# A constant offset of one on seven semaphores of the second (attention) phase: one extra increment by each owning engine, and the matching wait values

A Trainium2 kernel in raw Bass, reviewed for correctness before it was run.

## The reference

~~~python
import numpy as np
import jax
import jax.numpy as jnp
def _softmax(x, axis=-1):
    return jax.nn.softmax(x, axis=axis)
def _gelu(x):
    return jax.nn.gelu(x, approximate=True)
def _silu(x):
    return jax.nn.silu(x)
def _sigmoid(x):
    return jax.nn.sigmoid(x)
def _layernorm(x, axis=-1, eps=1e-5):
    m = jnp.mean(x, axis=axis, keepdims=True)
    v = jnp.var(x, axis=axis, keepdims=True)
    return (x - m) / jnp.sqrt(v + eps)
def _scatter_add(tgt, idx, src, axis=0):
    return tgt.at[idx].add(src)
def _segment_sum(src, seg, n):
    return jax.ops.segment_sum(src, seg, n)
kernel_name = 'mk_conv_seq_d2_conv_nchw512_80eca2'
def setup_inputs(seed: int = 0):
    np.random.seed(seed)
    _w = jnp.asarray
    def _rec_inputs():
        import jax
        import jax.numpy as jnp
        _gk = jax.random.key(seed)
        x = -0.0002928 + 1 * jax.random.normal(jax.random.fold_in(_gk, 1), (8, 512, 32, 32), jnp.float32)
        return x
    x = _rec_inputs()
    def _L0_conv_setup():
        import jax, jax.numpy as jnp
        import numpy as np
        B, C, H, W = (8, 512, 32, 32)
        HEADS = 8
        EPS = 1e-05
        def conv1x1(X, Wt, b):
            return jnp.einsum('co,bohw->bchw', Wt, X) + b[None, :, None, None]
        key = jax.random.key(seed)
        ks = jax.random.split(key, 9)
        s = 0.02
        f32 = jnp.float32
        return {'X': jax.random.normal(ks[0], (B, C, H, W), f32), 'Wq': jax.random.normal(ks[1], (C, C), f32) * s, 'bq': jnp.zeros((C,), f32), 'Wk': jax.random.normal(ks[2], (C, C), f32) * s, 'bk': jnp.zeros((C,), f32), 'Wv': jax.random.normal(ks[3], (C, C), f32) * s, 'bv': jnp.zeros((C,), f32), 'Wo': jax.random.normal(ks[4], (C, C), f32) * s, 'bo': jnp.zeros((C,), f32), 'gamma': jnp.ones((C,), f32), 'beta': jnp.zeros((C,), f32)}
    _L0_conv_all = _L0_conv_setup()
    _L0_conv_in = {k: v for k, v in _L0_conv_all.items() if k in ('Wq', 'bq', 'Wk', 'bk', 'Wv', 'bv', 'Wo', 'bo', 'gamma', 'beta', )}
    del _L0_conv_all
    def _L1_conv_setup():
        import jax, jax.numpy as jnp
        import numpy as np
        B, C, H, W = (8, 512, 32, 32)
        NUM_HEADS = 8
        NUM_GROUPS = 32
        EPS = 1e-05
        def _group_norm(x, gamma, beta):
            b, c, l = x.shape
            xg = x.reshape(b, NUM_GROUPS, c // NUM_GROUPS * l)
            mean = jnp.mean(xg, axis=-1, keepdims=True)
            var = jnp.var(xg, axis=-1, keepdims=True)
            xn = ((xg - mean) * jax.lax.rsqrt(var + EPS)).reshape(b, c, l)
            return xn * gamma[None, :, None] + beta[None, :, None]
        key = jax.random.key(seed)
        ks = jax.random.split(key, 7)
        x = jax.random.normal(ks[0], (B, C, H, W), dtype=jnp.float32)
        gamma = jnp.ones((C,), dtype=jnp.float32)
        beta = jnp.zeros((C,), dtype=jnp.float32)
        w_qkv = jax.random.normal(ks[1], (3 * C, C), dtype=jnp.float32) * (1.0 / np.sqrt(C))
        b_qkv = jax.random.normal(ks[2], (3 * C,), dtype=jnp.float32) * 0.01
        w_proj = jax.random.normal(ks[3], (C, C), dtype=jnp.float32) * (1.0 / np.sqrt(C))
        b_proj = jax.random.normal(ks[4], (C,), dtype=jnp.float32) * 0.01
        return {'x': x, 'gamma': gamma, 'beta': beta, 'w_qkv': w_qkv, 'b_qkv': b_qkv, 'w_proj': w_proj, 'b_proj': b_proj}
    _L1_conv_all = _L1_conv_setup()
    _L1_conv_in = {k: v for k, v in _L1_conv_all.items() if k in ('gamma', 'beta', 'w_qkv', 'b_qkv', 'w_proj', 'b_proj', )}
    del _L1_conv_all
    return {
        "x": x,
        "L0_conv_Wq": _L0_conv_in["Wq"],
        "L0_conv_bq": _L0_conv_in["bq"],
        "L0_conv_Wk": _L0_conv_in["Wk"],
        "L0_conv_bk": _L0_conv_in["bk"],
        "L0_conv_Wv": _L0_conv_in["Wv"],
        "L0_conv_bv": _L0_conv_in["bv"],
        "L0_conv_Wo": _L0_conv_in["Wo"],
        "L0_conv_bo": _L0_conv_in["bo"],
        "L0_conv_gamma": _L0_conv_in["gamma"],
        "L0_conv_beta": _L0_conv_in["beta"],
        "L1_conv_gamma": _L1_conv_in["gamma"],
        "L1_conv_beta": _L1_conv_in["beta"],
        "L1_conv_w_qkv": _L1_conv_in["w_qkv"],
        "L1_conv_b_qkv": _L1_conv_in["b_qkv"],
        "L1_conv_w_proj": _L1_conv_in["w_proj"],
        "L1_conv_b_proj": _L1_conv_in["b_proj"],
    }
def reference(x, L0_conv_Wq, L0_conv_bq, L0_conv_Wk, L0_conv_bk, L0_conv_Wv, L0_conv_bv, L0_conv_Wo, L0_conv_bo, L0_conv_gamma, L0_conv_beta, L1_conv_gamma, L1_conv_beta, L1_conv_w_qkv, L1_conv_b_qkv, L1_conv_w_proj, L1_conv_b_proj):
    import jax
    import jax.numpy as jnp
    def _L0_conv_ref(X, Wq, bq, Wk, bk, Wv, bv, Wo, bo, gamma, beta):
        import jax, jax.numpy as jnp
        import numpy as np
        B, C, H, W = (8, 512, 32, 32)
        HEADS = 8
        EPS = 1e-05
        def conv1x1(X, Wt, b):
            return jnp.einsum('co,bohw->bchw', Wt, X) + b[None, :, None, None]
        b, c, h, w = X.shape
        d = c // HEADS
        n = h * w
        K = conv1x1(X, Wq, bq).reshape(b, HEADS, d, n)
        Q = conv1x1(X, Wk, bk).reshape(b, HEADS, d, n)
        V = conv1x1(X, Wv, bv).reshape(b, HEADS, d, n)
        M = jnp.einsum('bhmn,bhen->bhme', K, V)
        Out = jnp.einsum('bhme,bhmn->bhen', M, Q)
        Out = Out.reshape(b, c, h, w)
        Out = conv1x1(Out, Wo, bo) + X
        mean = Out.mean(axis=(0, 2, 3), keepdims=True)
        var = Out.var(axis=(0, 2, 3), keepdims=True)
        Out = (Out - mean) * jax.lax.rsqrt(var + EPS)
        return Out * gamma[None, :, None, None] + beta[None, :, None, None]
    def _L1_conv_ref(x, gamma, beta, w_qkv, b_qkv, w_proj, b_proj):
        import jax, jax.numpy as jnp
        import numpy as np
        B, C, H, W = (8, 512, 32, 32)
        NUM_HEADS = 8
        NUM_GROUPS = 32
        EPS = 1e-05
        def _group_norm(x, gamma, beta):
            b, c, l = x.shape
            xg = x.reshape(b, NUM_GROUPS, c // NUM_GROUPS * l)
            mean = jnp.mean(xg, axis=-1, keepdims=True)
            var = jnp.var(xg, axis=-1, keepdims=True)
            xn = ((xg - mean) * jax.lax.rsqrt(var + EPS)).reshape(b, c, l)
            return xn * gamma[None, :, None] + beta[None, :, None]
        b, c, h, w = x.shape
        L = h * w
        xf = x.reshape(b, c, L)
        xn = _group_norm(xf, gamma, beta)
        qkv = jnp.einsum('oc,bcl->bol', w_qkv, xn) + b_qkv[None, :, None]
        ch = c // NUM_HEADS
        q, k, v = jnp.split(qkv, 3, axis=1)
        bh = b * NUM_HEADS
        q = q.reshape(bh, ch, L)
        k = k.reshape(bh, ch, L)
        v = v.reshape(bh, ch, L)
        scale = 1.0 / np.sqrt(np.sqrt(ch))
        weight = jnp.einsum('bct,bcs->bts', q * scale, k * scale)
        weight = jax.nn.softmax(weight.astype(jnp.float32), axis=-1).astype(q.dtype)
        a = jnp.einsum('bts,bcs->bct', weight, v)
        hid = a.reshape(b, c, L)
        hid = jnp.einsum('oc,bcl->bol', w_proj, hid) + b_proj[None, :, None]
        return (xf + hid).reshape(b, c, h, w)
    def _gn(v, G=32, eps=1e-5):
        B_, C_, H_, W_ = v.shape
        g = v.reshape(B_, G, C_ // G, H_, W_)
        m = jnp.mean(g, axis=(2, 3, 4), keepdims=True)
        s = jnp.var(g, axis=(2, 3, 4), keepdims=True)
        return ((g - m) / jnp.sqrt(s + eps)).reshape(v.shape)
    def _ln_c(v, eps=1e-6):
        m = jnp.mean(v, axis=1, keepdims=True)
        s = jnp.var(v, axis=1, keepdims=True)
        return (v - m) / jnp.sqrt(s + eps)
    def _ln_t(v, eps=1e-5):
        m = jnp.mean(v, axis=-1, keepdims=True)
        s = jnp.var(v, axis=-1, keepdims=True)
        return (v - m) / jnp.sqrt(s + eps)
    def _to_tokens(v):
        B_, C_, H_, W_ = v.shape
        return v.reshape(B_, C_, H_ * W_).transpose(0, 2, 1)
    def _from_tokens(t, like):
        B_, C_, H_, W_ = like.shape
        return t.transpose(0, 2, 1).reshape(B_, C_, H_, W_)
    x = _L0_conv_ref(x, L0_conv_Wq, L0_conv_bq, L0_conv_Wk, L0_conv_bk, L0_conv_Wv, L0_conv_bv, L0_conv_Wo, L0_conv_bo, L0_conv_gamma, L0_conv_beta)
    x = _L1_conv_ref(x, L1_conv_gamma, L1_conv_beta, L1_conv_w_qkv, L1_conv_b_qkv, L1_conv_w_proj, L1_conv_b_proj)
    return x
_drawn_inputs = setup_inputs
def setup_inputs(seed=0):
    import zlib
    import numpy as np
    out = dict(_drawn_inputs(seed))
    spreads = {'L0_conv_bq': (0.0, 0.1),
     'L0_conv_bk': (0.0, 0.1),
     'L0_conv_bv': (0.0, 0.1),
     'L0_conv_bo': (0.0, 0.8),
     'L0_conv_gamma': (1.0, 0.2),
     'L0_conv_beta': (0.0, 0.1),
     'L1_conv_gamma': (1.0, 0.2),
     'L1_conv_beta': (0.0, 0.1)}
    factors = {'L1_conv_b_qkv': 6.138, 'L1_conv_b_proj': 6.26}
    for name, (base, spread) in spreads.items():
        noise = np.random.default_rng([zlib.crc32(name.encode()), seed]).standard_normal(out[name].shape)
        drawn = base * np.exp(spread * noise) if base else spread * noise
        out[name] = jnp.asarray(drawn.astype(out[name].dtype))
    for name, factor in factors.items():
        out[name] = (out[name] * factor).astype(out[name].dtype)
    return out
~~~

## The kernel before

This version passed the check below.

Parts that the change does not touch are left out, as marked.

~~~python
from contextlib import ExitStack
import numpy as np
import concourse.bass as bass
from concourse import mybir
F32 = mybir.dt.float32
F32R = mybir.dt.float32r
BF16 = mybir.dt.bfloat16
ALU = mybir.AluOpType
ACT = mybir.ActivationFunctionType
AX_X = mybir.AxisListType.X
B, C, N = 8, 512, 1024
P = 128
HEADS = 8
D = C // HEADS
CT = C // P
NT = N // P
HALF = 512
NH = N // HALF
GROUPS = 32
GC = C // GROUPS
EPS = 1e-5
GRAN = 16
HI, LO = 0, 1
THREE = ((HI, HI), (HI, LO), (LO, HI))
# ... lines 25 to 39 left out
def build(nc, x, wq_t, wv_t, wk, wo_t, bq0, bv0, bk0, bo0, gamma0, beta0, gamma1, beta1, w1, bqkv1, bproj1, out):
    y_dram = nc.dram_tensor("y_dram", [B, C, N], F32).ap()
    w1_dram = nc.dram_tensor("w1_dram", [GRAN, P, 2, CT, P], F32R).ap()
# ... lines 43 to 49 left out
    with ExitStack() as ctx:
        def sb(name, shape, dt):
            return ctx.enter_context(nc.sbuf_tensor(name, shape, dt))
        def sem(name):
            return ctx.enter_context(nc.semaphore(name))
        R_SIZE, A_SIZE = 152 * 256, 50 * 256
# ... lines 56 to 89 left out
        SMALL = 720
# ... lines 91 to 111 left out
        psum = [ctx.enter_context(nc.psum_tensor(f"psum{i}", [P, 2, HALF], F32)) for i in range(4)]
# ... lines 113 to 158 left out
        scores_full = sem("scores_full")
        probs_ready = sem("probs_ready")
        pv_done = sem("pv_done")
        sum_step = sem("sum_step")
        o_ready = sem("o_ready")
        o_normed = sem("o_normed")
        hid_hi_done = sem("hid_hi_done")
        hid_lo_done = sem("hid_lo_done")
        res_loaded = sem("res_loaded")
        res_scaled = sem("res_scaled")
        out_stored = sem("out_stored")
        block = ctx.enter_context(nc.Block())
        KV, U0, A0, RING0 = 2 * NT, 2 * NT, 2 * NT + CT, 2 * NT + 2 * CT
        FREE0 = KV + CT
        def ring_bank(t):
            return bank(4 + t % 4)
        PAIRS = CT
        QK, SMAX, SUMS = 2 * NH, 2 * NT * NH, NH
        WORK0 = QK + SMAX + 1 + NT
        WORK = PAIRS * (QK + SMAX + 1 + SUMS) + NT + CT * NH
        assert WORK % 2 == 0
        NEXT = QK + SMAX + 1
        def qk_used(b, p):
            return b * WORK + (WORK0 + p * (NEXT + SUMS) + QK)
        def sums_used(b, p, last):
            if p == 0:
                return b * WORK + (WORK0 - CT * NH - (NT - 4))
            return b * WORK + (WORK0 + p * (NEXT + SUMS) + (0 if last and p == PAIRS - 1 else 1))
        def proj_used(b, t, last):
            return b * WORK + (WORK0 + WORK - CT * NH - (NEXT + NT if last else 0) + t)
        SCALE = 1.0 / float(np.sqrt(D))
        class Tally:
            def __init__(self):
                self.base, self.n, self.started = 0, 0, False
            def start(self, b):
                self.base, self.n, self.started = b * WORK, WORK0, True
            def next(self):
                self.n += 1
                return self.base + self.n, bank(6 + self.n % 2)
            def upto(self, n=0):
                return self.base + self.n - n
        @block.sync
        def _(sp):
            weights = (wq_t, wv_t, wk, wo_t)
            for w in range(2):
                sp.dma_start(w32[:, w], rows(weights[w])).then_inc(w_loaded[w], 16)
            for h in range(NH):
                sp.dma_start(x32[:, :, h * HALF:(h + 1) * HALF], x_v[0, :, :, h * HALF:(h + 1) * HALF]).then_inc(x_loaded[h], 16)
            for i, (to, of) in enumerate((
                    (bias_rows[:, 0], bq0.rearrange("(a n) -> a n", a=1).to_broadcast([P, C])),
                    (bias_rows[:, 1], bv0.rearrange("(a n) -> a n", a=1).to_broadcast([P, C])))):
                sp.dma_start(to, of).then_inc(consts_loaded, 16)
            for to, of in ((bo_c, bo0), (bk_c, bk0), (g0_c, gamma0), (b0_c, beta0), (g1_c, gamma1), (b1_c, beta1),
                           (bp_c, bproj1), (bqkv_c, bqkv1)):
                with nc.allow_non_contiguous_dma(reason="a bias column, 2 KB in all"):
                    sp.dma_start(to, column(of)).then_inc(consts_loaded, 16)
            for w in range(2, 4):
                sp.wait_ge(w_lo_done, w - 1)
                sp.dma_start(w32[:, w % 2], rows(weights[w])).then_inc(w_loaded[w % 2], 16)
            with sp.Fori(0, B - 1) as b:
                for h in range(NH):
                    sp.wait_ge(x_lo_done, b * NH + h + 1)
                    cols = slice(h * HALF, (h + 1) * HALF)
                    sp.dma_start(x32[:, :, cols], x_v[b + 1, :, :, cols]).then_inc(x_loaded[h], 16)
                for h in range(NH):
                    sp.wait_ge(y_ready, b * NH * CT + (h + 1) * CT)
                    sp.dma_start(y_v[b, :, :, h * HALF:(h + 1) * HALF], y32[:, h]).then_inc(y_stored[h], 16)
            for h in range(NH):
                sp.wait_ge(y_ready, (B - 1) * NH * CT + (h + 1) * CT)
                sp.dma_start(y_v[B - 1, :, :, h * HALF:(h + 1) * HALF], y32[:, h]).then_inc(y_stored[h], 16)
            for h in range(NH):
                sp.wait_ge(y_stored[h], 16 * B)
            sp.wait_ge(gran_stored, GRAN * 16)
            def pieces(first, n):
                return f(w1_dram[first:first + n].rearrange("g p a j m -> p g (a j m)"))
            def load_stream(slot, first):
                sp.dma_start(f(w_s[:, slot].rearrange("p g a j m -> p g (a j m)")), pieces(first, 2)).then_inc(ws_loaded[slot], 16)
            def load_y(b, us_):
                for u in us_:
                    if u >= 2:
                        sp.wait_ge(xn_lo_done, b * NH * CT + u - 1)
                    src = y_v[b, :, u // NH, u % NH * HALF:(u % NH + 1) * HALF]
                    sp.dma_start(y_half[:, u % 2], src).then_inc(y_half_loaded[u % 2], 16)
            load_stream(1, 0)
            load_y(0, range(NH * CT))
            sp.dma_start(f(w_v1.rearrange("p g a j m -> p g (a j m)")), pieces(3 * CT, CT)).then_inc(wv1_loaded, 16)
            load_stream(0, 2)
            sp.wait_ge(work_full, QK)
            load_stream(1, 4)
            def batch1(b, last):
                sp.wait_ge(work_full, qk_used(b, 0))
                load_stream(0, 6)
                sp.wait_ge(work_full, qk_used(b, 1))
                load_stream(1, 10 if last else 0)
                if not last:
                    load_y(b + 1, range(2))
                sp.wait_ge(work_full, qk_used(b, 2))
                load_stream(0, 8)
                if not last:
                    load_y(b + 1, range(2, NH * CT))
                    sp.wait_ge(work_full, qk_used(b, 3))
                    load_stream(1, 10)
                sp.wait_ge(pv_done, (b + 1) * PAIRS * NT)
                sp.wait_ge(sum_step, (b + 1) * PAIRS * 2 * (NT - 1))
                sp.dma_start(res32, y_v[b]).then_inc(res_loaded, 16)
                for o in range(CT):
                    sp.wait_ge(work_free, proj_used(b, (o + 1) * NH, last))
                    sp.dma_start(out_v[b, :, o], res32[:, o]).then_inc(out_stored, 16)
                    if not last and o % 2:
                        load_stream(o // 2, 2 + o // 2 * 2)
            with sp.Fori(0, B - 1) as b:
                batch1(b, False)
            batch1(B - 1, True)
            sp.wait_ge(out_stored, B * CT * 16)
        @block.gpsimd
        def _(pool):
            pool.memset(eye_wide, 0.0).then_inc(pool_step, 1)
            pool.memset(eye, 0.0).then_inc(pool_step, 1)
            pool.memset(mask[:, :, :], 0.0).then_inc(pool_step, 1)
            pool.memset(group_avg, 1.0 / GC).then_inc(pool_step, 1)
            pool.memset(ones64, 1.0).then_inc(pool_step, 1)
            pool.memset(f(ms), 0.0).then_inc(pool_step, 1)
            pool.wait_ge(pool_step, 6)
            mid = eye_wide[:, C - P:C]
            pool.affine_select(out=mid, in_=mid, compare_op=ALU.not_equal, fill=1.0, base=0,
                               pattern=[[-1, P]], channel_multiplier=1).then_inc(pool_step, 1)
            pool.wait_ge(pool_step, 7)
            pool.affine_select(out=eye, in_=eye, compare_op=ALU.not_equal, fill=1.0, base=0,
                               pattern=[[-1, P]], channel_multiplier=1).then_inc(pool_step, 1)
            for h in range(2):
                pool.wait_ge(pool_step, 8 + h)
                pool.affine_select(out=mask[32 * h:32 * h + 32, :, :], in_=mask[32 * h:32 * h + 32, :, :],
                                   compare_op=ALU.not_equal, fill=-1.0, base=0,
                                   pattern=[[-1, NT], [0, P]], channel_multiplier=1).then_inc(pool_step, 1)
            blocks = group_avg.rearrange("p (g c) -> p g c", c=GC)
            pool.wait_ge(pool_step, 10)
            pool.affine_select(out=blocks, in_=blocks, compare_op=ALU.is_ge, fill=0.0, base=0,
                               pattern=[[-GC, P // GC], [0, GC]], channel_multiplier=1).then_inc(pool_step, 1)
            pool.wait_ge(pool_step, 11)
            pool.affine_select(out=blocks, in_=blocks, compare_op=ALU.is_ge, fill=0.0, base=GC - 1,
                               pattern=[[GC, P // GC], [0, GC]], channel_multiplier=-1).then_inc(pool_step, 1)
            pool.wait_ge(pool_step, 12)
            pool.sem_inc(consts_ready, 1)
            with pool.Fori(0, GRAN) as g:
                pool.wait_ge(gran_stored, g * 16)
                pool.dma_start(gran32, w1[g]).then_inc(gran_loaded, 16)
                pool.wait_ge(gran_loaded, g * 16 + 16)
                pool.tensor_tensor(gran_s[:, HI], gran32, ones64[:, 0:1].unsqueeze(1).to_broadcast([P, CT, P]), ALU.mult).then_inc(gran_split, 1)
                pool.wait_ge(gran_split, g * 2 + 1)
                pool.tensor_tensor(gran_s[:, LO], gran32, f(gran_s[:, HI]), ALU.subtract).then_inc(gran_split, 1)
                pool.wait_ge(gran_split, g * 2 + 2)
                pool.dma_start(w1_dram[g], gran_s).then_inc(gran_stored, 16)
            pool.wait_ge(gran_stored, GRAN * 16)
            pool.wait_ge(y_full, B * NH * CT)
            n = 0
            for h in range(2):
                pad = slice(D - h * D, 2 * D - h * D)
                pick = slice(D - h * D, D - h * D + NT)
                for to, value in ((q_b[pad, h], 0.0), (k_b[pad, 0, h], 0.0), (k_b[pad, 1, h], 0.0),
                                  (k_b[pick, 0, h], 1.0), (k_b[pick, 1, h], 1.0)):
                    if n:
                        pool.wait_ge(pads_ready, n)
                    pool.memset(f(to), value).then_inc(pads_ready, 1)
                    n += 1
            def batch1(b, last):
                for p in range(PAIRS):
                    for i in range(1, NT):
                        for h in range(2):
                            if i == 1 and h == 0:
                                pool.wait_ge(work_full, sums_used(b, p, last))
                            pool.wait_ge(probs_ready, b * PAIRS * 2 * NT + p * 2 * NT + 2 * i + h + 1)
                            pool.wait_ge(sum_step, b * PAIRS * 2 * (NT - 1) + p * 2 * (NT - 1) + 2 * (i - 1) + h)
                            pool.tensor_tensor(p_sum[:, h], probs[:, 0, h] if i == 1 else p_sum[:, h],
                                               probs[:, i % 2, h], ALU.add).then_inc(sum_step, 1)
            with pool.Fori(0, B - 1) as b:
                batch1(b, False)
            batch1(B - 1, True)
        @block.scalar
        def _(act):
            for w, to in enumerate((w_q, w_v)):
                act.wait_ge(w_loaded[w], 16)
                act.activation(to[:, HI], w32[:, w], ACT.Copy).then_inc(w_hi_done, 1)
            def later_weights():
                for w, to in ((2, w_k), (3, w_o)):
                    act.wait_ge(w_loaded[w % 2], 32)
                    act.activation(to[:, HI], w32[:, w % 2], ACT.Copy).then_inc(w_hi_done, 1)
            def batch(b, first):
                for h in range(NH):
                    cols = slice(h * HALF, (h + 1) * HALF)
                    act.wait_ge(x_loaded[h], b * 16 + 16)
                    if not first:
                        act.wait_ge(y_full, b * NH * CT - CT * (NH - 1 - h))
                    act.activation(xs[:, HI, :, cols], x32[:, :, cols], ACT.Copy).then_inc(x_hi_done, 1)
                if first:
                    later_weights()
                for t in range(KV):
                    act.wait_ge(ring_free, b * FREE0 + t + 1)
                    if t // 2 < 2:
                        act.wait_ge(m_full, b * CT)
                    else:
                        act.wait_ge(kv_used, b * (NT - 1) + t // 2 - 1)
                    act.activation((ks, vs)[t % 2][:, t // 2 % 2, HI], kv32[:, t % 2], ACT.Copy).then_inc(hi_done, 1)
# ... lines 361 to 377 left out
            def norm_half(b, u):
                j, cols = u // NH, slice(u % NH * HALF, (u % NH + 1) * HALF)
                act.wait_ge(xn_made, b * NH * CT + u + 1)
                act.activation(xn[:, HI, j, cols], y_half[:, u % 2], ACT.Copy).then_inc(xn_hi_done, 1)
            def qk_hi(b, pair, par, i, count):
                n, ps = work.next()
                act.wait_ge(work_full, n)
                of_k, cols = i // 2, slice(i % 2 * HALF, (i % 2 + 1) * HALF)
                bias = bqkv_c[:, of_k * CT + pair:of_k * CT + pair + 1]
                to = (q_a, k_a)[of_k]
                for h in range(2):
                    rows_ = slice(h * D, h * D + D)
                    act.activation(to[rows_, par, h, cols], ps[rows_, :], ACT.Identity, bias=bias[rows_]).then_inc(qk_hi_done, 1)
                if of_k:
                    act.wait_ge(qk_hi_done, 2 * (count + i + 1))
                    for h in range(2):
                        rows_, others = slice(h * D, h * D + D), slice(D - h * D, 2 * D - h * D)
                        act.activation(k_a[others, par, h, cols], f(k_a[rows_, par, h, cols]), ACT.Copy).then_inc(k_twice, 1)
            def q_b_hi(par):
                for h in range(2):
                    rows_ = slice(h * D, h * D + D)
                    act.activation(q_b[rows_, h], f(q_a[rows_, par, h]), ACT.Copy).then_inc(q_b_ready, 1)
            def hid_hi(b, pair, h):
                cols = slice(h * HALF, (h + 1) * HALF)
                act.wait_ge(o_normed, b * PAIRS * NH + pair * NH + h + 1)
                act.activation(hid[:, HI, pair, cols], o32[:, cols], ACT.Identity,
                               bias=bqkv_c[:, 2 * CT + pair:2 * CT + pair + 1]).then_inc(hid_hi_done, 1)
            for i, (v, root) in enumerate(((bn_var, bn_scale), (gn_in, gn_tmp))):
                act.wait_ge(var_ready, i + 1)
                act.activation(root, v, ACT.Sqrt).then_inc(root_ready, 1)
            act.wait_ge(norm_ready, 1)
            for u in range(NH * CT):
                norm_half(0, u)
            for i in range(QK):
                qk_hi(0, 0, 0, i, 0)
            q_b_hi(0)
            def batch1(b, last):
                work.start(b)
                for p in range(PAIRS):
                    more = p < PAIRS - 1 or not last
                    par, pairs = (p + 1) % 2, b * PAIRS + p
                    for i in range(NT):
                        for h in range(2):
                            act.wait_ge(scores_full, pairs * 2 * NT + 2 * i + h + 1)
                            if h == 0 and i >= 2:
                                act.wait_ge(pv_done, pairs * NT + i - 1)
                            if i >= 2:
                                act.wait_ge(sum_step, pairs * 2 * (NT - 1) + 2 * (max(i - 2, 1) - 1) + h + 1)
                            elif p == 0 and i == 0 and h == 0:
                                act.wait_ge(sum_step, pairs * 2 * (NT - 1))
                                act.wait_ge(pv_done, pairs * NT)
                                act.wait_ge(out_stored, b * CT * 16)
                            elif p:
                                act.wait_ge(sum_step, pairs * 2 * (NT - 1) - 2 * (1 - i) - 1 + h)
                            act.activation(probs[:, i % 2, h], psum[h][:, :, :].rearrange("p a n -> p (a n)"), ACT.Exp,
                                           scale=SCALE).then_inc(probs_ready, 1)
                        if p and i < 2:
                            work.next()
                        if p and 1 <= i < 3:
                            hid_hi(b, p - 1, i - 1)
                        if more and i < QK:
                            qk_hi(b, (p + 1) % PAIRS, par, i, (pairs + 1) * QK)
                        if more and i >= QK:
                            for _ in range(SMAX // (NT - QK)):
                                work.next()
                        if p == 2 and not last and i >= QK:
                            if i == QK:
                                act.wait_ge(work_full, qk_used(b, 2))
                            for u in range(2 * (i - QK), 2 * (i - QK) + 2):
                                norm_half(b + 1, u)
                    if more:
                        work.next()
                        q_b_hi(par)
                    act.wait_ge(hid_lo_done, pairs * NH)
                    act.wait_ge(pv_done, (pairs + 1) * NT)
                    act.activation(o32, psum[2][:, :, :].rearrange("p a n -> p (a n)"), ACT.Copy).then_inc(o_ready, 1)
                for h in range(NH):
                    hid_hi(b, PAIRS - 1, h)
                act.wait_ge(res_loaded, (b + 1) * 16)
                for o in range(CT):
                    act.activation(res32[:, o], res32[:, o], ACT.Identity, scale=bn_scale[:, o:o + 1],
                                   bias=res_bias[:, o:o + 1]).then_inc(res_scaled, 1)
            with act.Fori(0, B - 1) as b:
                batch1(b, False)
            batch1(B - 1, True)
        @block.vector
        def _(dve):
            def split_w(w, to):
                dve.wait_ge(w_hi_done, w + 1)
                dve.tensor_tensor(to[:, LO], w32[:, w % 2], f(to[:, HI]), ALU.subtract).then_inc(w_lo_done, 1)
            split_w(0, w_q)
            split_w(1, w_v)
            dve.wait_ge(consts_loaded, 10 * 16)
            dve.tensor_copy(bk_s[:, :, HI], bk_c).then_inc(dve_step, 1)
            dve.wait_ge(dve_step, 1)
            dve.tensor_tensor(bk_s[:, :, LO], bk_c, f(bk_s[:, :, HI]), ALU.subtract).then_inc(dve_step, 1)
            dve.wait_ge(consts_ready, 1)
            FIRST, STEPS = 2, 4 * CT // 2 + 1
            def batch(b, first):
# ... lines 477 to 488 left out
                for t in range(KV):
                    dve.wait_ge(ring_full, b * RING0 + t + 1)
                    dve.wait_ge(lo_done, b * RING0 + max(0, t - 1))
                    dve.tensor_tensor(kv32[:, t % 2], ring_bank(t), bias_rows[:, t % 2], ALU.add).then_inc(ring_free, 1)
                    if t:
# ... lines 494 to 515 left out
                for g in range(CT):
                    dve.wait_ge(ring_full, b * RING0 + A0 + g + 1)
                    dve.wait_ge(lo_done, b * RING0 + A0 + max(0, g - 1))
                    dve.tensor_tensor(kv32[:, g % 2], ring_bank(A0 + g), eye_wide[:, C - P - g * P:2 * C - P - g * P],
                                      ALU.add).then_inc(ring_free, 1)
# ... lines 521 to 529 left out
                for h in range(NH):
                    for o in range(CT):
                        dve.wait_ge(y_ready, b * NH * CT + h * CT + o + 1)
                        if first:
                            to = stats[:, o, h, :]
                        else:
                            to = stats[:, o, bass.ds(b * NH + h, 1), :].rearrange("p a k -> p (a k)")
                        dve.bn_stats(to, y32[:, h, o]).then_inc(y_counted, 1)
# ... lines 538 to 593 left out
            def norm_lo(b, u):
                j, cols = u // NH, slice(u % NH * HALF, (u % NH + 1) * HALF)
                dve.wait_ge(xn_hi_done, b * NH * CT + u + 1)
                dve.tensor_tensor(xn[:, LO, j, cols], y_half[:, u % 2], f(xn[:, HI, j, cols]), ALU.subtract).then_inc(xn_lo_done, 1)
            def qk_lo(pair, par, i, count):
                n, ps = work.next()
                dve.wait_ge(qk_hi_done, 2 * (count + i + 1))
                of_k, cols = i // 2, slice(i % 2 * HALF, (i % 2 + 1) * HALF)
                bias = bqkv_c[:, of_k * CT + pair:of_k * CT + pair + 1]
                for h in range(2):
                    rows_, others = slice(h * D, h * D + D), slice(D - h * D, 2 * D - h * D)
                    to = k_b[rows_, par, h, cols] if of_k else q_a[others, par, h, cols]
                    ins = dve.scalar_tensor_tensor(out=to, in0=ps[rows_, :], scalar=bias[rows_],
                                                   in1=f((q_a, k_a)[of_k][rows_, par, h, cols]),
                                                   op0=ALU.add, op1=ALU.subtract)
                ins.then_inc(work_free, 1)
            def max_tile(t):
                n, ps = work.next()
                h, tile, half = t // (NT * NH), t // NH % NT, t % NH
                dve.wait_ge(work_full, n)
                dve.reduce_max(max2[:, h, tile, half:half + 1], ps, AX_X).then_inc(work_free, 1)
            def max_join():
                dve.wait_ge(work_free, work.upto())
                dve.tensor_tensor(max_cols[:, 0:2, 0:NT], max2[:, :, :, 0], max2[:, :, :, 1], ALU.max).then_inc(max_ready, 1)
            def max_rows(pairs):
                n, ps = work.next()
                dve.wait_ge(work_full, n)
                dve.wait_ge(scores_full, pairs * 2 * NT)
                for h in range(2):
                    of = ps[32 * h:32 * h + NT, 0:P].unsqueeze(1).to_broadcast([NT, NT, P])
                    to = q_b[D - h * D:D - h * D + NT, h].rearrange("p (j t) -> p j t", j=NT)
                    ins = dve.tensor_tensor(to, of, mask[32 * h:32 * h + NT, :, :], ALU.mult)
                ins.then_inc(work_free, 1)
            def v_tile(b, i):
                n, ps = work.next()
                dve.wait_ge(work_full, n)
                if i == 0:
                    dve.wait_ge(pv_done, b * PAIRS * NT)
                dve.tensor_copy(v_t[:, i], ps).then_inc(work_free, 1)
            def normalise(b, pair, h):
                n, ps = work.next()
                cols, halves = slice(h * HALF, (h + 1) * HALF), b * PAIRS * NH + pair * NH + h
                dve.wait_ge(work_full, n)
                dve.wait_ge(o_normed, halves)
                dve.reciprocal(recip, ps).then_inc(work_free, 1)
                if h == 0:
                    dve.wait_ge(o_ready, b * PAIRS + pair + 1)
                dve.wait_ge(work_free, n)
                dve.tensor_tensor(o32[:, cols], o32[:, cols], recip, ALU.mult).then_inc(o_normed, 1)
            def hid_lo(b, pair, h):
                cols = slice(h * HALF, (h + 1) * HALF)
                dve.wait_ge(hid_hi_done, b * PAIRS * NH + pair * NH + h + 1)
                dve.scalar_tensor_tensor(out=hid[:, LO, pair, cols], in0=o32[:, cols],
                                         scalar=bqkv_c[:, 2 * CT + pair:2 * CT + pair + 1],
                                         in1=f(hid[:, HI, pair, cols]), op0=ALU.add, op1=ALU.subtract).then_inc(hid_lo_done, 1)
            dve.wait_ge(pads_ready, 10)
            dve.wait_ge(norm_ready, 1)
            norm(0, 0)
            for u in range(1, NH * CT + 1):
                if u < NH * CT:
                    norm(0, u)
                norm_lo(0, u - 1)
            for i in range(QK):
                qk_lo(0, 0, i, 0)
            for t in range(SMAX):
                max_tile(t)
            max_join()
            max_rows(0)
            for i in range(NT):
                v_tile(0, i)
            def batch1(b, last):
                work.start(b)
                for p in range(PAIRS):
                    more = p < PAIRS - 1 or not last
                    par, pairs = (p + 1) % 2, b * PAIRS + p
                    for i in range(NT):
                        if p and i < 2:
                            normalise(b, p - 1, i)
                        if more and i < QK:
                            qk_lo((p + 1) % PAIRS, par, i, (pairs + 1) * QK)
# ... lines 674 to 705 left out
        def _(pe):
# ... lines 707 to 710 left out
            def batch(b, first):
# ... lines 712 to 727 left out
                for n in range(NT):
                    if n % (NT // NH) == 0:
                        pe.wait_ge(x_lo_done, b * NH + n // (NT // NH) + 1)
                    for which, w in enumerate((w_q, w_v)):
                        t = 2 * n + which
                        pe.wait_ge(ring_free, b * FREE0 + max(0, t - 3))
                        product(ring_bank(t), [(xs[:, i, j, n * P:(n + 1) * P], w[:, k, j])
                                               for j in range(CT) for i, k in THREE]).then_inc(ring_full, 1)
# ... lines 736 to 768 left out
                pe.matmul(bank(6 + i)[:, 0:CT * B], group_avg, of.rearrange("p j b -> p (j b)"),
                          start=True, stop=True).then_inc(gn_averaged, 1)
            work = Tally()
            def next_tile():
                n, ps = work.next()
                if work.started or work.n > 2:
                    pe.wait_ge(work_free, n - 2)
                return ps
            def qk_tile(slot, i):
                piece, cols = i // 2, slice(i % 2 * HALF, (i % 2 + 1) * HALF)
                product(next_tile(), [(w_s[:, slot, piece, w, j], xn[:, m, j, cols])
                                      for j in range(CT) for w, m in THREE]).then_inc(work_full, 1)
            def max_tile(par, t):
                h, tile, half = t // (NT * NH), t // NH % NT, t % NH
                pe.matmul(next_tile(), q_a[:, par, h, tile * P:(tile + 1) * P],
                          k_a[:, par, h, half * HALF:(half + 1) * HALF], start=True, stop=True).then_inc(work_full, 1)
            def max_turn(pairs):
                pe.wait_ge(max_ready, pairs + 1)
                pe.transpose(next_tile()[:, 0:P], max_cols.rearrange("p h t -> p (h t)"), eye).then_inc(work_full, 1)
            def v_tile(i):
                product(next_tile(), [(xn[:, m, j, i * P:(i + 1) * P], w_v1[:, :, w, j])
                                      for j in range(CT) for w, m in THREE]).then_inc(work_full, 1)
            def scores(pairs, par, i):
                for h in range(2):
                    pe.wait_ge(probs_ready, pairs * 2 * NT + 2 * max(i - 1, 0) + (h + 1 if i else 0))
                    keys = slice(i * P, (i + 1) * P)
                    for first, (k, q) in ((True, (k_a[:, par, h, keys], q_a[:, par, h])), (False, (k_b[:, par, h, keys], q_b[:, h]))):
                        for half in range(NH):
                            last = pe.matmul(psum[h][:, half], k, q[:, half * HALF:(half + 1) * HALF], start=first, stop=not first)
                    last.then_inc(scores_full, 1)
            def weigh(b, p, i):
                pairs = b * PAIRS + p
                pe.wait_ge(probs_ready, pairs * 2 * NT + 2 * i + 2)
                if i == 0:
                    pe.wait_ge(o_ready, pairs)
                for half in range(NH):
                    for h in range(2):
                        head = slice((2 * p + h) * D, (2 * p + h + 1) * D)
                        last = pe.matmul(psum[2][h * D:(h + 1) * D, half], v_t[:, i, head],
                                         probs[:, i % 2, h, half * HALF:(half + 1) * HALF], start=(i == 0), stop=(i == NT - 1))
                last.then_inc(pv_done, 1)
            def sums(pairs, half):
                ps = next_tile()
                pe.wait_ge(sum_step, (pairs + 1) * 2 * (NT - 1))
                for h in range(2):
                    last = pe.matmul(ps[h * D:(h + 1) * D, :], ones64, p_sum[:, h, half * HALF:(half + 1) * HALF],
                                     start=True, stop=True)
                last.then_inc(work_full, 1)
            pe.wait_ge(xn_lo_done, NH * CT)
            pe.wait_ge(ws_loaded[1], 16)
            for i in range(QK):
                qk_tile(1, i)
            pe.wait_ge(k_twice, QK)
            pe.wait_ge(work_free, QK)
            for t in range(SMAX):
                max_tile(0, t)
            max_turn(0)
            pe.wait_ge(wv1_loaded, 16)
            for i in range(NT):
                v_tile(i)
            pe.wait_ge(work_free, WORK0)
            def batch1(b, last):
                work.start(b)
                loads = b * ((PAIRS + 2) // 2)
                for p in range(PAIRS):
                    more = p < PAIRS - 1 or not last
                    par, pairs = p % 2, b * PAIRS + p
                    for i in range(NT):
                        if i == 0:
                            pe.wait_ge(q_b_ready, 2 * pairs + 2)
                            pe.wait_ge(work_free, work.upto())
                        scores(pairs, par, i)
                        if p and i < 2:
                            sums(pairs - 1, i)
                        if i:
                            weigh(b, p, i - 1)
                        if more and i < QK:
                            if i == 0:
                                slot = p % 2
                                pe.wait_ge(ws_loaded[slot], (loads + p // 2 + 1 + slot) * 16)
                                if p == PAIRS - 1:
                                    pe.wait_ge(xn_lo_done, (b + 2) * NH * CT)
                            qk_tile(slot, i)
                        if more and i >= QK:
                            if i == QK:
                                pe.wait_ge(work_free, work.upto())
                                pe.wait_ge(k_twice, (pairs + 2) * QK)
                            for t in range(SMAX // (NT - QK)):
                                max_tile(1 - par, (i - QK) * (SMAX // (NT - QK)) + t)
                    if more:
                        max_turn(pairs + 1)
                    weigh(b, p, NT - 1)
                for i in range(NT):
                    if not last:
                        v_tile(i)
                    if 2 <= i < 4:
                        sums(b * PAIRS + PAIRS - 1, i - 2)
                pe.wait_ge(hid_lo_done, (b + 1) * PAIRS * NH)
                for t in range(CT * NH):
                    o, cols = t // NH, slice(t % NH * HALF, (t % NH + 1) * HALF)
                    slot, piece = o // 2, o % 2
                    if t % (2 * NH) == 0:
                        n_load = (loads + 3 + slot) - (1 if last and slot else 0)
                        pe.wait_ge(ws_loaded[slot], n_load * 16)
                    product(next_tile(), [(w_s[:, slot, piece, w, j], hid[:, m, j, cols])
                                          for j in range(CT) for w, m in THREE]).then_inc(work_full, 1)
            with pe.Fori(0, B - 1) as b:
                batch1(b, False)
            batch1(B - 1, True)
def kernel(**inputs):
    import numpy as _np
    import concourse.bacc as _bacc
    from concourse import mybir as _mybir
    from concourse.bass_utils import run_bass_kernel_spmd as _run
    a = {k: _np.asarray(v) for k, v in inputs.items()}
    qkv, proj = a["L1_conv_w_qkv"], a["L1_conv_w_proj"]
    order = [qkv[i * C + p * P:i * C + (p + 1) * P] for p in range(CT) for i in range(2)]
    order += [proj[p * P:(p + 1) * P] for p in range(CT)]
    order += [qkv[2 * C + p * P:2 * C + (p + 1) * P] for p in range(CT)]
    w1 = _np.stack([w.T.reshape(CT, P, P).transpose(1, 0, 2) for w in order])
    host = {
        "x": a["x"].reshape(B, C, N),
# ... lines 891 to 898 left out
    for name, v in host.items():
        v = _np.ascontiguousarray(v)
        arrays[name] = v
        args.append(nc.dram_tensor(name, v.shape, _mybir.dt.from_np(v.dtype), kind="ExternalInput").ap())
    args.append(nc.dram_tensor("out", (B, C, N), F32, kind="ExternalOutput").ap())
# ... lines 904 to 907 left out
~~~

## The change

Seven semaphores of the attention phase have waits whose value is zero on the first trip of the batch loop: `out_stored`, `sum_step`, `probs_ready`, `o_ready`, `hid_lo_done`, `o_normed` and `pv_done`. Each now receives one plain `sem_inc` of `ONE` from the engine that owns it, before the loop starts, and every wait on it is raised by `ONE`. The first-trip waits then have a positive value that is really met by an increment, while every later wait keeps its meaning.

~~~diff
--- before.py
+++ after.py
@@ -186,8 +186,9 @@
             return b * WORK + (WORK0 + p * (NEXT + SUMS) + (0 if last and p == PAIRS - 1 else 1))
         def proj_used(b, t, last):
             return b * WORK + (WORK0 + WORK - CT * NH - (NEXT + NT if last else 0) + t)
         SCALE = 1.0 / float(np.sqrt(D))
+        ONE = 1
         class Tally:
             def __init__(self):
                 self.base, self.n, self.started = 0, 0, False
             def start(self, b):
@@ -227,8 +228,9 @@
                 sp.wait_ge(y_ready, (B - 1) * NH * CT + (h + 1) * CT)
                 sp.dma_start(y_v[B - 1, :, :, h * HALF:(h + 1) * HALF], y32[:, h]).then_inc(y_stored[h], 16)
             for h in range(NH):
                 sp.wait_ge(y_stored[h], 16 * B)
+            sp.sem_inc(out_stored, ONE)
             sp.wait_ge(gran_stored, GRAN * 16)
             def pieces(first, n):
                 return f(w1_dram[first:first + n].rearrange("g p a j m -> p g (a j m)"))
             def load_stream(slot, first):
@@ -257,10 +259,10 @@
                 if not last:
                     load_y(b + 1, range(2, NH * CT))
                     sp.wait_ge(work_full, qk_used(b, 3))
                     load_stream(1, 10)
-                sp.wait_ge(pv_done, (b + 1) * PAIRS * NT)
-                sp.wait_ge(sum_step, (b + 1) * PAIRS * 2 * (NT - 1))
+                sp.wait_ge(pv_done, ONE + (b + 1) * PAIRS * NT)
+                sp.wait_ge(sum_step, ONE + (b + 1) * PAIRS * 2 * (NT - 1))
                 sp.dma_start(res32, y_v[b]).then_inc(res_loaded, 16)
                 for o in range(CT):
                     sp.wait_ge(work_free, proj_used(b, (o + 1) * NH, last))
                     sp.dma_start(out_v[b, :, o], res32[:, o]).then_inc(out_stored, 16)
@@ -268,9 +270,9 @@
                         load_stream(o // 2, 2 + o // 2 * 2)
             with sp.Fori(0, B - 1) as b:
                 batch1(b, False)
             batch1(B - 1, True)
-            sp.wait_ge(out_stored, B * CT * 16)
+            sp.wait_ge(out_stored, ONE + B * CT * 16)
         @block.gpsimd
         def _(pool):
             pool.memset(eye_wide, 0.0).then_inc(pool_step, 1)
             pool.memset(eye, 0.0).then_inc(pool_step, 1)
@@ -308,8 +310,9 @@
                 pool.tensor_tensor(gran_s[:, LO], gran32, f(gran_s[:, HI]), ALU.subtract).then_inc(gran_split, 1)
                 pool.wait_ge(gran_split, g * 2 + 2)
                 pool.dma_start(w1_dram[g], gran_s).then_inc(gran_stored, 16)
             pool.wait_ge(gran_stored, GRAN * 16)
+            pool.sem_inc(sum_step, ONE)
             pool.wait_ge(y_full, B * NH * CT)
             n = 0
             for h in range(2):
                 pad = slice(D - h * D, 2 * D - h * D)
@@ -325,10 +328,10 @@
                     for i in range(1, NT):
                         for h in range(2):
                             if i == 1 and h == 0:
                                 pool.wait_ge(work_full, sums_used(b, p, last))
-                            pool.wait_ge(probs_ready, b * PAIRS * 2 * NT + p * 2 * NT + 2 * i + h + 1)
-                            pool.wait_ge(sum_step, b * PAIRS * 2 * (NT - 1) + p * 2 * (NT - 1) + 2 * (i - 1) + h)
+                            pool.wait_ge(probs_ready, ONE + b * PAIRS * 2 * NT + p * 2 * NT + 2 * i + h + 1)
+                            pool.wait_ge(sum_step, ONE + b * PAIRS * 2 * (NT - 1) + p * 2 * (NT - 1) + 2 * (i - 1) + h)
                             pool.tensor_tensor(p_sum[:, h], probs[:, 0, h] if i == 1 else p_sum[:, h],
                                                probs[:, i % 2, h], ALU.add).then_inc(sum_step, 1)
             with pool.Fori(0, B - 1) as b:
                 batch1(b, False)
@@ -398,14 +401,16 @@
                     rows_ = slice(h * D, h * D + D)
                     act.activation(q_b[rows_, h], f(q_a[rows_, par, h]), ACT.Copy).then_inc(q_b_ready, 1)
             def hid_hi(b, pair, h):
                 cols = slice(h * HALF, (h + 1) * HALF)
-                act.wait_ge(o_normed, b * PAIRS * NH + pair * NH + h + 1)
+                act.wait_ge(o_normed, ONE + b * PAIRS * NH + pair * NH + h + 1)
                 act.activation(hid[:, HI, pair, cols], o32[:, cols], ACT.Identity,
                                bias=bqkv_c[:, 2 * CT + pair:2 * CT + pair + 1]).then_inc(hid_hi_done, 1)
             for i, (v, root) in enumerate(((bn_var, bn_scale), (gn_in, gn_tmp))):
                 act.wait_ge(var_ready, i + 1)
                 act.activation(root, v, ACT.Sqrt).then_inc(root_ready, 1)
+            act.sem_inc(probs_ready, ONE)
+            act.sem_inc(o_ready, ONE)
             act.wait_ge(norm_ready, 1)
             for u in range(NH * CT):
                 norm_half(0, u)
             for i in range(QK):
@@ -419,17 +424,17 @@
                     for i in range(NT):
                         for h in range(2):
                             act.wait_ge(scores_full, pairs * 2 * NT + 2 * i + h + 1)
                             if h == 0 and i >= 2:
-                                act.wait_ge(pv_done, pairs * NT + i - 1)
+                                act.wait_ge(pv_done, ONE + pairs * NT + i - 1)
                             if i >= 2:
-                                act.wait_ge(sum_step, pairs * 2 * (NT - 1) + 2 * (max(i - 2, 1) - 1) + h + 1)
+                                act.wait_ge(sum_step, ONE + pairs * 2 * (NT - 1) + 2 * (max(i - 2, 1) - 1) + h + 1)
                             elif p == 0 and i == 0 and h == 0:
-                                act.wait_ge(sum_step, pairs * 2 * (NT - 1))
-                                act.wait_ge(pv_done, pairs * NT)
-                                act.wait_ge(out_stored, b * CT * 16)
+                                act.wait_ge(sum_step, ONE + pairs * 2 * (NT - 1))
+                                act.wait_ge(pv_done, ONE + pairs * NT)
+                                act.wait_ge(out_stored, ONE + b * CT * 16)
                             elif p:
-                                act.wait_ge(sum_step, pairs * 2 * (NT - 1) - 2 * (1 - i) - 1 + h)
+                                act.wait_ge(sum_step, ONE + pairs * 2 * (NT - 1) - 2 * (1 - i) - 1 + h)
                             act.activation(probs[:, i % 2, h], psum[h][:, :, :].rearrange("p a n -> p (a n)"), ACT.Exp,
                                            scale=SCALE).then_inc(probs_ready, 1)
                         if p and i < 2:
                             work.next()
@@ -447,10 +452,10 @@
                                 norm_half(b + 1, u)
                     if more:
                         work.next()
                         q_b_hi(par)
-                    act.wait_ge(hid_lo_done, pairs * NH)
-                    act.wait_ge(pv_done, (pairs + 1) * NT)
+                    act.wait_ge(hid_lo_done, ONE + pairs * NH)
+                    act.wait_ge(pv_done, ONE + (pairs + 1) * NT)
                     act.activation(o32, psum[2][:, :, :].rearrange("p a n -> p (a n)"), ACT.Copy).then_inc(o_ready, 1)
                 for h in range(NH):
                     hid_hi(b, PAIRS - 1, h)
                 act.wait_ge(res_loaded, (b + 1) * 16)
@@ -627,26 +632,28 @@
             def v_tile(b, i):
                 n, ps = work.next()
                 dve.wait_ge(work_full, n)
                 if i == 0:
-                    dve.wait_ge(pv_done, b * PAIRS * NT)
+                    dve.wait_ge(pv_done, ONE + b * PAIRS * NT)
                 dve.tensor_copy(v_t[:, i], ps).then_inc(work_free, 1)
             def normalise(b, pair, h):
                 n, ps = work.next()
                 cols, halves = slice(h * HALF, (h + 1) * HALF), b * PAIRS * NH + pair * NH + h
                 dve.wait_ge(work_full, n)
-                dve.wait_ge(o_normed, halves)
+                dve.wait_ge(o_normed, ONE + halves)
                 dve.reciprocal(recip, ps).then_inc(work_free, 1)
                 if h == 0:
-                    dve.wait_ge(o_ready, b * PAIRS + pair + 1)
+                    dve.wait_ge(o_ready, ONE + b * PAIRS + pair + 1)
                 dve.wait_ge(work_free, n)
                 dve.tensor_tensor(o32[:, cols], o32[:, cols], recip, ALU.mult).then_inc(o_normed, 1)
             def hid_lo(b, pair, h):
                 cols = slice(h * HALF, (h + 1) * HALF)
                 dve.wait_ge(hid_hi_done, b * PAIRS * NH + pair * NH + h + 1)
                 dve.scalar_tensor_tensor(out=hid[:, LO, pair, cols], in0=o32[:, cols],
                                          scalar=bqkv_c[:, 2 * CT + pair:2 * CT + pair + 1],
                                          in1=f(hid[:, HI, pair, cols]), op0=ALU.add, op1=ALU.subtract).then_inc(hid_lo_done, 1)
+            dve.sem_inc(hid_lo_done, ONE)
+            dve.sem_inc(o_normed, ONE)
             dve.wait_ge(pads_ready, 10)
             dve.wait_ge(norm_ready, 1)
             norm(0, 0)
             for u in range(1, NH * CT + 1):
@@ -789,32 +796,33 @@
                 product(next_tile(), [(xn[:, m, j, i * P:(i + 1) * P], w_v1[:, :, w, j])
                                       for j in range(CT) for w, m in THREE]).then_inc(work_full, 1)
             def scores(pairs, par, i):
                 for h in range(2):
-                    pe.wait_ge(probs_ready, pairs * 2 * NT + 2 * max(i - 1, 0) + (h + 1 if i else 0))
+                    pe.wait_ge(probs_ready, ONE + pairs * 2 * NT + 2 * max(i - 1, 0) + (h + 1 if i else 0))
                     keys = slice(i * P, (i + 1) * P)
                     for first, (k, q) in ((True, (k_a[:, par, h, keys], q_a[:, par, h])), (False, (k_b[:, par, h, keys], q_b[:, h]))):
                         for half in range(NH):
                             last = pe.matmul(psum[h][:, half], k, q[:, half * HALF:(half + 1) * HALF], start=first, stop=not first)
                     last.then_inc(scores_full, 1)
             def weigh(b, p, i):
                 pairs = b * PAIRS + p
-                pe.wait_ge(probs_ready, pairs * 2 * NT + 2 * i + 2)
+                pe.wait_ge(probs_ready, ONE + pairs * 2 * NT + 2 * i + 2)
                 if i == 0:
-                    pe.wait_ge(o_ready, pairs)
+                    pe.wait_ge(o_ready, ONE + pairs)
                 for half in range(NH):
                     for h in range(2):
                         head = slice((2 * p + h) * D, (2 * p + h + 1) * D)
                         last = pe.matmul(psum[2][h * D:(h + 1) * D, half], v_t[:, i, head],
                                          probs[:, i % 2, h, half * HALF:(half + 1) * HALF], start=(i == 0), stop=(i == NT - 1))
                 last.then_inc(pv_done, 1)
             def sums(pairs, half):
                 ps = next_tile()
-                pe.wait_ge(sum_step, (pairs + 1) * 2 * (NT - 1))
+                pe.wait_ge(sum_step, ONE + (pairs + 1) * 2 * (NT - 1))
                 for h in range(2):
                     last = pe.matmul(ps[h * D:(h + 1) * D, :], ones64, p_sum[:, h, half * HALF:(half + 1) * HALF],
                                      start=True, stop=True)
                 last.then_inc(work_full, 1)
+            pe.sem_inc(pv_done, ONE)
             pe.wait_ge(xn_lo_done, NH * CT)
             pe.wait_ge(ws_loaded[1], 16)
             for i in range(QK):
                 qk_tile(1, i)
@@ -862,9 +870,9 @@
                     if not last:
                         v_tile(i)
                     if 2 <= i < 4:
                         sums(b * PAIRS + PAIRS - 1, i - 2)
-                pe.wait_ge(hid_lo_done, (b + 1) * PAIRS * NH)
+                pe.wait_ge(hid_lo_done, ONE + (b + 1) * PAIRS * NH)
                 for t in range(CT * NH):
                     o, cols = t // NH, slice(t % NH * HALF, (t % NH + 1) * HALF)
                     slot, piece = o // 2, o % 2
                     if t % (2 * NH) == 0:
~~~

## The check

The check is the build for the chip, then a run in the instruction-level simulator with its race detector on. The run must end, and the outputs must be finite and agree with the reference within bounds. The ways it can end:

A. it passes
B. a data race: two accesses to the same memory (SBUF, PSUM or DRAM) that nothing orders, a PSUM bank conflict among them
C. a semaphore race: a wait that different increments can meet, or an increment or clear that is not ordered with a wait and can change what the wait sees
D. deadlock or hang: instructions wait on each other for ever, whether the build finds the cycle, the simulator stops, or the run times out
E. NaN or inf turns up in an output or on the way
F. wrong values: finite, but they differ from the reference by more than the check allows
G. a read of memory that was never written or still holds another tile's data, or an access out of bounds
H. the build refuses the kernel: no space, an operand or instruction that the hardware rules do not allow, or a check of the builder such as low-precision accumulation
I. the chip stops the program with an error

## The review, before the run

No buffer, shape, address or arithmetic operation changes. The version before passed, so the questions are whether every wait moved with its semaphore, whether the new increments are ordered with the old ones, and whether a new wait can block.

**Owner of each increment.** An extra increment from a second engine could mix two unordered sources. That does not occur here.
- `sum_step`: `pool.sem_inc(sum_step, ONE)`; the counted increments are on `pool.tensor_tensor`.
- `probs_ready`, `o_ready`: `act.sem_inc`; counted on ACT activations.
- `hid_lo_done`, `o_normed`: `dve.sem_inc`; counted on DVE instructions.
- `pv_done`: `pe.sem_inc`; counted on the last matmul of `weigh`.
- `out_stored`: `sp.sem_inc`; counted by DMAs that SP issues later.

Each `sem_inc` stands earlier in the same instruction stream. Value 1 can therefore come only from it, and 1+k only after k counted increments.

**Waits against counts.**
- `probs_ready` grows by 16 per pair. The waits in `scores`, `weigh` and Pool's loop all carry `ONE`.
- `sum_step` grows by 14 per pair. For `p>0`, ACT at i=0, h=0 waits for 1+14·pairs−3. That is the eleventh add of the previous pair, which read tile 6 of head 0, the slot about to be overwritten. At i=1, h=1 it waits for 1+14·pairs, the last add. SP, Pool and `sums` are shifted too.
- `pv_done` grows by 8 per pair. SP, the three ACT waits and DVE's `v_tile` are shifted.
- `o_ready` grows by 1 per pair. `weigh` waits for 1+pairs and `normalise` for 1+pairs+1.
- `o_normed` and `hid_lo_done` grow by 2 per pair. The waits in `hid_hi`, `normalise`, ACT before its `o32` write, and PE before the projection (1+8(b+1)) all match.
- `out_stored` grows by 64 per batch. ACT waits for 1+64b, and SP ends on `ONE + B * CT * 16` = 513, the exact total.

No visible wait on the seven is left unshifted. The omitted DVE part of `batch1` is the only second-phase wait code not seen. Its `pv_done`, `o_ready`, `o_normed` and `hid_hi_done` waits sit in the visible helpers.

**Deadlock.**
- Pool increments after `gran_stored`, before it waits on `y_full`.
- SP increments after `y_stored`, before any load of this phase.
- ACT increments after the two `Sqrt` calls, which need only DVE's `var_ready`.
- DVE and PE increment before their first waits of this phase.

None of these points needs the new value from another engine, so no cycle arises. DVE's own wait `o_normed >= ONE + halves` is met at halves=0 by its earlier `sem_inc`.

**sem_inc as a completion signal.** A sequencer increment does not by itself prove that earlier engine work has finished. Nothing needs it to: the old wait was for zero, so the new one only adds order. Data waits still rest on increments attached to the producing instruction.

**Least trust: `out_stored`.** It mixes a plain +1 with DMA increments of 16. The Trainium skill's DMA page asks for a dedicated semaphore that is 0 at first DMA use, with waits at multiples of 16.

Numerically it holds. At 1+64b all four stores of every earlier batch must have landed in full. Batch b's stores cannot help early, since SP issues them after `work_free` reaches `proj_used`, which lies behind ACT's exponentials of batch b. Only a formal check in the builder or simulator could object.

**Reuse in flight.** `res32` is still loaded after all of the batch's `weigh` and add steps. The probabilities of the next batch still wait for the stores. `o32` is still rewritten only after both `hid_lo` halves and the last `weigh`.

**Build.** `sem_inc` is already used as `pool.sem_inc(consts_ready, 1)`. `ONE + b * ...` puts the integer on the left of a loop expression. The code already forms `2 * (count + i + 1)` from such expressions, so this is a small risk.

**Numerics and uninitialised reads.** Untouched.

Chances: A 84%, B 2%, C 5%, D 2%, E 0.5%, F 0.5%, G 0.5%, H 5%, I 0.5%.

Forecast: A

## The result

The version passed the check.

## Which parts matter

Each of these was run through the same check:

- the change without its part at lines 402 to 431 (from `act.wait_ge(o_normed, b * PAIRS * NH + pair * NH + h + 1)`) of the kernel before: deadlocked ("DeadlockException: Deadlock detected! / simulate(): machine quiescent with 23 timeline(s) still parked — deadlock: /   core 0 I-1325: parked on SemWait { wait: SyncWait { sync_type: semaphore, id: 149, ant_name: Some("scores_full"), wait_mode: sem_ge_reg, wait_value: None, wait_reg: Some("Activation_tmp_1321") }, receive_overhead_ns: 4 }")
- the change without its part at lines 649 to 803 (from `dve.wait_ge(pads_ready, 10)`) of the kernel before: failed with a data race ("PsumBankConflict: PSUM bank conflict (core 0): Activation READ(psum0) and the earlier PE WRITE(psum0) both use PSUM bank 0, partitions 0-31, and nothing orders them: the earlier instruction is PE instruction #4010 and engine Activation is only synchronized with PE instructions through #3991. Two engines may not access one 2048-byte PSUM bank within the same 32-partition quadrant at the same time, reads included and whether or not their bytes overlap (here partitions 0-127 on PE and 0-127 on Activation): the bank is one single-ported RAM per partition and")

## Why

The change holds because each of the seven semaphores keeps one source of counts per engine stream, and each wait moves by the same amount as its semaphore. The left-out runs show both halves of that rule on `probs_ready`.

**`probs_ready`, increment missing.** The part at lines 402 to 431 holds `act.sem_inc(probs_ready, ONE)`, `act.sem_inc(o_ready, ONE)`, the raised `o_normed` wait of `hid_hi` and most of ACT's raised waits in `batch1`.

Without it, PE's first call of `scores` has pairs=0, i=0, h=0 and waits for `probs_ready` at 1 + 0 + 0 + 0 = 1. That wait stands before the matmuls whose last one does `last.then_inc(scores_full, 1)`. ACT waits for `scores_full` at 0 + 0 + 0 + 1 = 1, and that wait stands before the `ACT.Exp` activation that does `.then_inc(probs_ready, 1)`. Each engine waits for an increment that the other has behind its own wait. The tool names ACT parked on `scores_full`, which agrees.

**`probs_ready`, wait not raised.** The part at lines 649 to 803 holds DVE's two `sem_inc` lines, both `probs_ready` waits on PE and PE's `o_ready` wait.

Without it, ACT still adds its extra one, while `scores` waits for the old values. At pairs=0, i=1, h=0 the old value is 0 + 0 + 1 = 1, and ACT's plain increment alone meets it. PE then writes `psum[0]` for the second key tile while ACT may still be reading the first. The run ended in a bank conflict between an Activation read and a PE write of psum0, which is this kind of pair. The message does not name the key tile and gives the PE write as the earlier of the two; the same slack of one exists at every later `i`, so the tile may be a later one. With `ONE` the value is 2, which needs the first exponential's own increment.

That run also lacks the increments of `hid_lo_done` and `o_normed`. By the code, ACT would then stop at the end of the first pair. Its wait for `hid_lo_done` at 1 stands before the `o32` copy that increments `o_ready`, and `hid_lo` waits for `hid_hi_done`, which ACT first increments past this stop. The conflict came first, so this stop was not run.

**The other semaphores.** In the code shown, `sum_step` is increased by Pool only, `pv_done` by PE only, and `o_normed` and `hid_lo_done` by DVE only. In each case the `sem_inc` precedes the counted increments in that engine's code. A wait raised without its increment would ask for one event too many, and the reverse would let a reader go one event early. No run left out the SP, Pool or PE increments (not run).

**`out_stored`.** Four stores of 16 per batch give 64. ACT waits for 1 + 64b and SP ends on 1 + 8·64 = 513, the exact total. Batch b's stores cannot fill ACT's wait of batch b, because SP issues them only after `work_free` reaches `proj_used`, far behind ACT's first exponential of that batch.

**What is not settled.** The version before passed with waits for zero, so nothing shows that the offset was needed. Each left-out part bundles several lines, so the runs do not judge single lines. They test the offsets of `probs_ready` directly; the other six rest on counting and on the pass.

## On a chip

The skill's DMA page asks that a DMA semaphore be dedicated, be 0 at its first DMA use, and be waited on at multiples of 16. `out_stored` now starts at 1 and is waited on at 1 + 64b. The simulator accepted this, and the code's counts come out exact, but it departs from that rule and nothing shown has run it on a chip.

## The review in hindsight

The forecast was right. The deciding step was to name one owner per semaphore, "Value 1 can therefore come only from it, and 1+k only after k counted increments", and then to compare every visible wait with that count. The check "The waits in `scores`, `weigh` and Pool's loop all carry `ONE`" covers the lines whose absence gave the bank conflict. The note "ACT increments after the two `Sqrt` calls, which need only DVE's `var_ready`" covers the increment whose absence gave the deadlock.

One statement was too strong: "The omitted DVE part of `batch1` is the only second-phase wait code not seen." The helper `norm`, called by DVE in the second phase, is also defined in lines left out. This did not affect the result.

The place given the least trust, `out_stored`, was reasonable to watch. The simulator raised no objection, and the point stays open only for a chip.

## What to carry to other kernels

When a semaphore gets a constant offset, move the increment and every wait on all engines together. The runs show both ways of failing: a raised wait without its increment deadlocked on a ping-pong between two engines, and an extra increment with waits left at the old value let a writer run one step early into a PSUM bank conflict. Put the extra increment in the engine that makes the counted ones, ahead of them in its code and ahead of any wait that depends on it. A semaphore that DMAs increment is a different case: the skill's rule is that it be 0 at its first DMA use, so an offset there is not shown to be safe on a chip. Then work out the first trips with real numbers, since a value of 1 met by the wrong event can be seen there.
